# A change to a kernel

A Trainium2 kernel in raw Bass. Each change is traced through the code before it is run; then its result is given, and at the end why.

## The inputs

From the reference program:

~~~python
kernel_name = 'mk_lm_tower_d4_tok_ids512_r4_db50ca'
~~~

The reference program's inputs, by name, type and shape:

~~~text
x: int32 [16, 128]
L0_tok_token_emb_table: float32 [512, 120]
L0_tok_type_emb_table: float32 [5, 8]
L0_tok_ln_gamma: float32 [128]
L0_tok_ln_beta: float32 [128]
L0_attn_ln1_g: float32 [128]
L0_attn_ln1_b: float32 [128]
L0_attn_Wq: float32 [128, 128]
L0_attn_bq: float32 [128]
L0_attn_Wk: float32 [128, 128]
L0_attn_bk: float32 [128]
L0_attn_Wv: float32 [128, 128]
L0_attn_bv: float32 [128]
L0_attn_Wo: float32 [128, 128]
L0_attn_bo: float32 [128]
L0_attn_ln2_g: float32 [128]
L0_attn_ln2_b: float32 [128]
L0_attn_W1: float32 [128, 512]
L0_attn_b1: float32 [512]
L0_attn_W2: float32 [512, 128]
L0_attn_b2: float32 [128]
L0_ffn_Wr: float32 [128, 8]
L0_ffn_br: float32 [8]
L0_ffn_W1: float32 [8, 128, 512]
L0_ffn_b1: float32 [8, 512]
L0_ffn_W2: float32 [8, 512, 128]
L0_ffn_b2: float32 [8, 128]
L1_attn_Wq: float32 [256, 128]
L1_attn_Wk: float32 [256, 128]
L1_attn_Wv: float32 [256, 128]
L1_attn_Ww: float32 [256, 128]
L1_attn_Wbeta: float32 [8, 128]
L1_attn_bbeta: float32 [8]
L1_attn_Wg: float32 [8, 128]
L1_attn_bg: float32 [8]
L1_attn_Wo: float32 [128, 256]
L1_ffn_Wg: float32 [128, 32]
L1_ffn_W1: float32 [32, 128, 128]
L1_ffn_b1: float32 [32, 128]
L1_ffn_W2: float32 [32, 128, 128]
L1_ffn_b2: float32 [32, 128]
L2_attn_wq: float32 [128, 1024]
L2_attn_bq: float32 [1024]
L2_attn_wk: float32 [128, 1024]
L2_attn_bk: float32 [1024]
L2_attn_wv: float32 [128, 1024]
L2_attn_bv: float32 [1024]
L2_attn_score_w: float32 [256, 1]
L2_attn_score_b: float32 [1]
L2_attn_fc_w: float32 [1024, 128]
L2_attn_fc_b: float32 [128]
L2_attn_ln_g: float32 [128]
L2_attn_ln_b: float32 [128]
L2_ffn_Wr: float32 [128, 8]
L2_ffn_br: float32 [8]
L2_ffn_W1: float32 [8, 128, 128]
L2_ffn_b1: float32 [8, 128]
L2_ffn_W2: float32 [8, 128, 128]
L2_ffn_b2: float32 [8, 128]
L3_attn_Wqk: float32 [128, 256]
L3_attn_bqk: float32 [256]
L3_attn_lepe_w: float32 [128, 1, 3]
L3_attn_lepe_b: float32 [128]
L3_ffn_router_w: float32 [64, 128]
L3_ffn_bias_corr: float32 [64]
L3_ffn_Wg: float32 [64, 128, 160]
L3_ffn_Wu: float32 [64, 128, 160]
L3_ffn_Wd: float32 [64, 160, 128]
L3_ffn_sWg: float32 [128, 128]
L3_ffn_sWu: float32 [128, 128]
L3_ffn_sWd: float32 [128, 128]
~~~

## The kernel

This version passes the check below. Parts that the changes do not touch are left out, as marked.

~~~python
import math
from contextlib import ExitStack
import concourse.bass as bass
from concourse import mybir
f32 = mybir.dt.float32
f16 = mybir.dt.float16
i32 = mybir.dt.int32
u32 = mybir.dt.uint32
ALU = mybir.AluOpType
ACT = mybir.ActivationFunctionType
AX = mybir.AxisListType
T = 128
B = 16
D = 128
EPS = 1e-5
class Own:
    def __init__(self, engine, sem, first=0):
        self.engine, self.sem, self.at = engine, sem, first
# ... lines 19 to 25 left out
        self.nc, self.ctx, self.count = nc, ExitStack(), 0
    def sb(self, name, shape, dt=f32):
        return self.ctx.enter_context(self.nc.sbuf_tensor(name, shape, dt))
# ... lines 29 to 43 left out
def turns(engine, count, turn):
    with engine.Fori(0, count // 2) as i:
        for p in range(2):
            turn(2 * i + p, p)
def sequences(engine, body, ahead=None, finish=None, count=B):
    if ahead is not None:
        ahead()
    body(0, 0, True, False)
    with engine.Fori(0, count // 2 - 1) as i:
        body(2 * i + 1, 1, False, False)
        body(2 * i + 2, 0, False, False)
    body(count - 1, 1, False, True)
    if finish is not None:
        finish(count - 1)
# ... lines 58 to 69 left out
        own = s.sem(name + "_own")
# ... lines 71 to 101 left out
def constants_and_embedding(nc, W, K):
    with Space(nc) as s:
# ... lines 104 to 116 left out
        own = s.sem("emb_own")
        NTOK = D - 8
# ... lines 119 to 162 left out
        self.before = s.sb("before", [T, T])
        self.after = s.sb("after", [T, T])
# ... lines 165 to 171 left out
def causal_linear_attention_block(nc, W, K, xin, x2):
    HEADS, DH = 8, 16
    HALF = HEADS // 2
    with Space(nc) as s:
# ... lines 176 to 213 left out
        p_t, p_qk, p_v, p_n, p_at, p_o = (s.ps("a0_p_" + n, [T, 512]) for n in ("t", "qk", "v", "n", "at", "o"))
# ... lines 215 to 225 left out
        with nc.Block() as block:
# ... lines 227 to 281 left out
                def body(b, p, first, last):
                    mask(b, 0)
                    if not last:
                        low(b + 1)
                    mask(b, 1)
                    if not last:
                        elu(b + 1, 1 - p)
                        values(b + 1, 1 - p)
                    if not first:
                        finish(b - 1)
                    v.wait_ge(n_ps, b + 1)
                    chain = Own(v, own, 2 * b)
                    chain.done(nc.vector.tensor_scalar(den[:], num[:, :, DH], 1e-6, None, ALU.max))
                    chain.done(nc.vector.reciprocal(rden[:], den[:]))
                    nc.vector.tensor_tensor(at_[:].rearrange("t (h d) -> t h d", h=HEADS), num[:, :, 0:DH],
                                            per_row(rden[:], DH), ALU.mult).then_inc(at_ready, 1)
# ... lines 298 to 317 left out
                def body(b, p, first, last):
                    if not last:
                        transposed(b + 1)
                        biased(b + 1)
                    if not first:
                        finish(b - 1)
                sequences(act, body, ahead, finish)
            @block.tensor
            def _(pe):
# ... lines 327 to 358 left out
                def body(b, p, first, last):
# ... lines 360 to 380 left out
def dense_ffn_block(nc, W, K, x2):
    CH = 4
    with Space(nc) as s:
# ... lines 384 to 389 left out
        b2 = s.sb("f_b2", [T, D])
# ... lines 391 to 408 left out
        p_h = s.ps("f_p_h", [T, CH, 2, T])
        hs_ready, t_ps, h2t_ready, h_ps, hid_ready, y_ps, y_done, base_ready = (s.sem("f_" + n) for n in (
            "hs_ready", "t_ps", "h2t_ready", "h_ps", "hid_ready", "y_ps", "y_done", "base_ready"))
        with nc.Block() as block:
# ... lines 413 to 425 left out
            def _(v):
# ... lines 427 to 429 left out
                def turn(b, p):
                    v.wait_ge(y_ps, b + 1)
                    nc.vector.tensor_tensor(K.h[:, bass.ds(2 * b, 2), :], K.h[:, bass.ds(2 * b, 2), :], p_y[p][:, 0:2],
                                            ALU.add).then_inc(y_done, 1)
                turns(v, PAIRS, turn)
            @block.scalar
            def _(act):
# ... lines 437 to 439 left out
                def body(b, p, first, last):
                    for c in range(CH):
                        act.wait_ge(h_ps, 2 * b + c // 2 + 1)
                        nc.scalar.activation(hid[:, c], p_h[:, c], ACT.Relu, bias=b1[:, c:c + 1]).then_inc(hid_ready, 1)
                        if c == 1 and not last:
                            transposed(b + 1, 1 - p)
                sequences(act, body, lambda: transposed(0, 0), count=PAIRS)
            @block.tensor
            def _(pe):
# ... lines 449 to 453 left out
                def body(b, p, first, last):
                    pe.wait_ge(h2t_ready, b + 1)
                    for c in range(CH):
                        last_ = nc.tensor.matmul(p_h[:, c], w1[:, c], h2t[:, p], start=True, stop=True)
                        if c % 2:
                            last_.then_inc(h_ps, 1)
                    if not last:
                        transpose_in(b + 1, 1 - p)
                    pe.wait_ge(y_done, b + 1)
                    for u in range(2):
                        for c in range(CH):
                            pe.wait_ge(hid_ready, CH * b + c + 1)
                            last_ = nc.tensor.matmul(p_y[p][:, u], hid[:, c, u], w2[:, c], start=c == 0, stop=c == CH - 1)
                    last_.then_inc(y_ps, 1)
# ... lines 468 to 477 left out
SLOTS = 128
NTOK = B * T
class Route:
    def __init__(self, s, name, experts, picks, tiles):
        self.experts, self.picks, self.tiles = experts, picks, tiles
# ... lines 483 to 485 left out
        self.expert_of = s.sb(name + "_expert_of", [1, tiles], i32)
def router_logits_block(nc, name, K, xn, xn_dram, w_dram, experts, logits, bias_dram=None):
    Q = 4
    with Space(nc) as s:
        w = s.sb(name + "_wr", [D, experts])
        bias = s.sb(name + "_br", [T, experts])
        xt = s.sb(name + "_xt", [D, B, T])
        p_t = [s.ps(f"{name}_p_t{k}", [D, Q, T]) for k in range(B // Q)]
        p_l = [s.ps(f"{name}_p_l{k}", [T, 512]) for k in range(B // Q)]
        stored, loads, t_ps, xt_ready, l_ps = (s.sem(name + "_" + n) for n in (
# ... lines 496 to 540 left out
def sort_block(nc, name, K, route, index, chosen=None, capacity=None):
    E, P, NT = route.experts, route.picks, route.tiles
    COLS = B * E
    NB = max(1, COLS // 512)
    with Space(nc) as s:
        iota_e = s.sb(name + "_iota_e", [T, E])
        iota_row = s.sb(name + "_iota_row", [T, 256])
        iota_h = s.sb(name + "_iota_h", [T, 256], f16)
# ... lines 549 to 568 left out
        keep = s.sb(name + "_keep", [T, B, P])
        second = s.sb(name + "_second", [T, B, P])
        part_i = s.sb(name + "_part_i", [T, B, P], i32)
        lo = s.sb(name + "_lo", [T, B, P])
        hi = s.sb(name + "_hi", [T, B, P])
        R = 8
        columns = s.sb(name + "_columns", [T, 3, B * P])
        cur = s.sb(name + "_cur", [T, 2, 3, R])
        low_hot = s.sb(name + "_low_hot", [T, 2, R, SLOTS], f16)
        high_tok = s.sb(name + "_high_tok", [T, 2, R, NT], f16)
        zeros_h = s.sb(name + "_zeros_h", [T, SLOTS], f16)
        p_rank = s.ps(name + "_p_rank", [T, NB, min(512, COLS)])
# ... lines 581 to 590 stand in the diff
                g.iota(iota_e[:], pattern=[[1, E]], base=0, channel_multiplier=0,
                       allow_small_or_imprecise_dtypes=True)
                g.iota(iota_row[:], pattern=[[1, 256]], base=0, channel_multiplier=0,
                       allow_small_or_imprecise_dtypes=True)
                g.iota(iota_h[:], pattern=[[1, 256]], base=0, channel_multiplier=0,
                       allow_small_or_imprecise_dtypes=True)
                g.iota(token[:], pattern=[[T, B]], base=0, channel_multiplier=1,
                       allow_small_or_imprecise_dtypes=True)
                g.memset(zeros_h[:], 0.0)
# ... lines 600 to 605 stand in the diff
                v.wait_ge(consts, 1)
                def flat(a):
                    return a[:].rearrange("t b k -> t (b k)")
                def one_hot(k, out):
                    return nc.vector.tensor_tensor(out, per_tile(iota_e[:], B), per_row(index[:, :, k], E),
                                                   ALU.is_equal)
# ... lines 612 to 614 left out
                for k in range(P):
# ... lines 616 to 621 left out
                nc.vector.tensor_copy(sums_h[:], sums[:]).then_inc(mask_ready, 1)
                if capacity is None:
                    v.wait_ge(cnt_ps, 1)
# ... lines 625 to 630 left out
                    v.wait_ge(col_ps, 1)
                    chain.done(nc.vector.tensor_scalar(col_i[:], p_col[0:E, 0:1], float(SLOTS - 1), None, ALU.add))
                    chain.done(nc.vector.tensor_scalar(col_i[:], col_i[:], 7, None, ALU.arith_shift_right))
                    nc.vector.tensor_copy(col_f[:], col_i[:]).then_inc(col_ready, 1)
                    v.wait_ge(cum_ps, 1)
                    chain.done(nc.vector.tensor_copy(cum[:], p_col[0:E, 0:1]))
                    nc.vector.tensor_scalar(passed[:], iota_row[0:E, 0:NT], cum[:, 0:1], None,
                                            ALU.is_ge).then_inc(passed_ready, 1)
# ... lines 639 to 672 left out
                nc.vector.tensor_copy(columns[:, 0], lo[:].rearrange("t b k -> t (b k)"))
                nc.vector.tensor_copy(columns[:, 1], hi[:].rearrange("t b k -> t (b k)"))
                chain.done(nc.vector.tensor_copy(columns[:, 2].rearrange("t (b k) -> t b k", k=P), per_row(token[:], P)))
                v.sem_inc(hots_used, 2)
                def turn(i, p):
                    v.wait_ge(hots_used, i + 1)
# ... lines 679 to 686 stand in the diff
                            last.then_inc(hots, 1)
                turns(v, B * P // R, turn)
                v.wait_ge(who_ps, 1)
                nc.vector.tensor_copy(route.who[:], p_who[:, 0:NT])
            @block.tensor
            def _(pe):
                pe.wait_ge(mask_ready, 1)
# ... lines 694 to 696 left out
                if capacity is None:
                    nc.tensor.matmul(p_cnt[:, 0:E], ones_h[:], sums_h[:, B, :], start=True, stop=True).then_inc(cnt_ps, 1)
                    nc.tensor.matmul(p_col[0:E, 0:1], sums_h[:, B, :], ones_h[:, 0:1], start=True,
                                     stop=True).then_inc(col_ps, 1)
# ... lines 701 to 704 left out
                last.then_inc(rank_ps, 1)
                if capacity is None:
                    pe.wait_ge(col_ready, 1)
                    nc.tensor.matmul(p_col[0:E, 0:1], K.up_to[0:E, 0:E], col_f[:], start=True, stop=True).then_inc(cum_ps, 1)
                    pe.wait_ge(passed_ready, 1)
                    nc.tensor.matmul(p_col[0:1, 0:NT], K.ones[0:E, 0:1], passed[:], start=True, stop=True).then_inc(te_ps, 1)
                nc.tensor.matmul(p_who[:, 0:NT], zeros_h[:], iota_h[:, 0:NT], start=True, stop=False)
                def turn(i, p):
# ... lines 713 to 718 stand in the diff
                turns(pe, B * P // R, turn)
                nc.tensor.matmul(p_who[:, 0:NT], zeros_h[:], iota_h[:, 0:NT], start=False, stop=True).then_inc(who_ps, 1)
class ExpertWeights:
    def __init__(self, s, name, experts, chunks, w1, b1_t, w2, b2):
        E, CH = experts, chunks
        self.chunks = chunks
        self.w1 = s.sb(name + "_w1a", [D, E, CH * T])
        self.w2 = s.sb(name + "_w2a", [T, E, CH * D])
        self.b1 = s.sb(name + "_b1a", [T, E, CH])
        self.b2 = s.sb(name + "_b2a", [T, E, D])
        self.loads = s.sem(name + "_loads")
        self.count = 16 * (3 + CH)
        self.sources = w1, b1_t, w2, b2
    def load(self, nc):
        w1, b1_t, w2, b2 = self.sources
        with nc.Block() as block:
            @block.sync
            def _(sp):
# ... lines 737 to 741 left out
                sp.dma_start(self.b2[:].rearrange("p e n -> p (e n)"),
                             b2.rearrange("e n -> (e n)").partition_broadcast(T)).then_inc(self.loads, 16)
def expert_tiles_block(nc, name, K, route, xn_dram, o_dram, weights):
    E, NT, CH = route.experts, route.tiles, weights.chunks
    w1a, w2a, b1a, b2a = weights.w1, weights.w2, weights.b1, weights.b2
    U = 4
    TURNS = NT // U
    assert NT % (2 * U) == 0
    with Space(nc) as s:
# ... lines 751 to 758 stand in the diff
        p_h = [s.ps(f"{name}_p_h{u}", [T, 4, SLOTS]) for u in range(U)]
        stored = [s.sem(f"{name}_stored{half}") for half in range(U // 2)]
        who_ready, w_ready, t_ps, xgt_ready, h_ps, hid_ready, o_ps, ob_ready = (
            [s.sem(f"{name}_{n}{u}") for u in range(U)] for n in (
                "who_ready", "w_ready", "t_ps", "xgt_ready", "h_ps", "hid_ready", "o_ps", "ob_ready"))
        gathered = [[s.sem(f"{name}_gathered{p}_{u}") for u in range(U)] for p in range(2)]
        with nc.Block() as block:
            @block.gpsimd
            def _(g):
                for u in range(U):
                    g.sem_inc(t_ps[u], 2)
                def turn(i, p):
                    for u in range(U):
                        g.wait_ge(t_ps[u], i + 1)
                        g.tensor_copy(who2[:, p, u:u + 1], route.who[:, bass.ds(U * i + u, 1)]).then_inc(who_ready[u], 1)
                        g.wait_ge(who_ready[u], i + 1)
                        g.nop(nofuse=True)
                        g.indirect_dma_start(out=xg[:, p, u, :], out_offset=None, in_=xn_dram,
                                             in_offset=bass.IndirectOffsetOnAxis(ap=who2[:, p, u:u + 1], axis=0)
                                             ).then_inc(gathered[p][u], 16)
                turns(g, TURNS, turn)
            @block.sync
            def _(sp):
                for u in range(U):
                    sp.sem_inc(ob_ready[u], 1)
                def turn(i, p):
                    for half in range(U // 2):
                        pair = slice(2 * half, 2 * half + 2)
                        for u in (2 * half, 2 * half + 1):
                            sp.wait_ge(ob_ready[u], i + 2)
                        sp.dma_start(o_dram[bass.ds((U * i + 2 * half) * SLOTS, 2 * SLOTS), :].rearrange(
                            "(u p) c -> p u c", p=SLOTS), ob[:, pair, :]).then_inc(stored[half], 16)
                turns(sp, TURNS, turn)
                for half in range(U // 2):
                    sp.wait_ge(stored[half], 16 * TURNS + 16)
            @block.tensor
            def _(pe):
                pe.wait_ge(weights.loads, weights.count)
                def turn(i, p):
                    for u in range(U):
                        pe.wait_ge(gathered[p][u], 8 * (i - p) + 16)
                        pe.wait_ge(ob_ready[u], i + 1)
                        nc.tensor.transpose(p_t[u][:, 0], xg[:, p, u, :], K.ident[:]).then_inc(t_ps[u], 1)
                    for u in range(U):
# ... lines 803 to 809 stand in the diff
                        e = pe.value_load(route.expert_of[0:1, bass.ds(U * i + u, 1)], min_val=0, max_val=E - 1)
                        for c in range(CH):
                            pe.wait_ge(hid_ready[u], CH * i + c + 1)
                            last = nc.tensor.matmul(p_t[u][:, 3], hid[:, u, c],
                                                    w2a[:, bass.ds(e, 1), c * D:(c + 1) * D].rearrange(
                                                        "p e n -> p (e n)"), start=c == 0, stop=c == CH - 1)
                        last.then_inc(o_ps[u], 1)
                turns(pe, TURNS, turn)
            @block.scalar
            def _(act):
                def turn(i, p):
                    for u in range(U):
                        act.wait_ge(t_ps[u], i + 3)
                        nc.scalar.activation(xgt[:, u, :], p_t[u][:, 0], ACT.Copy).then_inc(xgt_ready[u], 1)
                    for u in range(U):
# ... lines 825 to 851 stand in the diff
    TURNS = B // (2 * n_seq)
    with Space(nc) as s:
        at = s.sb(name + "_at", [T, 2, R], i32)
        og = s.sb(name + "_og", [T, 2, R, D])
        at_ready = [s.sem(f"{name}_at_ready{u}") for u in range(2)]
        used = [s.sem(f"{name}_used{u}") for u in range(2)]
        got = [[s.sem(f"{name}_got{u}_{r}") for r in range(R)] for u in range(2)]
        own = s.sem(name + "_own")
        dest_c = route.dest[:].rearrange("t b k -> t (b k)")
        gate_c = route.gate[:].rearrange("t b k -> t (b k)")
        with nc.Block() as block:
            @block.gpsimd
            def _(g):
                for u in range(2):
                    g.sem_inc(used[u], 1)
                with g.Fori(0, TURNS) as i:
                    for u in range(2):
                        g.wait_ge(used[u], i + 1)
                        g.tensor_copy(at[:, u, :], dest_c[:, bass.ds((2 * i + u) * R, R)]).then_inc(at_ready[u], 1)
# ... lines 871 to 893 left out
def top1_experts(nc, W, K, name, experts, chunks, soft_gate):
    NT = 8 * -(-(NTOK // SLOTS + experts - 1) // 8)
    xn_dram = nc.dram_tensor(name + "_xn_dram", (NTOK, D), f32, kind="Internal").ap()
    o_dram = nc.dram_tensor(name + "_o_dram", (NT * SLOTS, D), f32, kind="Internal").ap()
    with Space(nc) as s:
        route = Route(s, name, experts, 1, NT)
        weights = ExpertWeights(s, name, experts, chunks, W[name + "_W1"], W[name + "_b1_t"], W[name + "_W2"],
                                W[name + "_b2"])
        with Space(nc) as s2:
# ... lines 903 to 911 left out
            own = s2.sem(name + "_own")
# ... lines 913 to 946 left out
def householder_attention(nc, W, K):
    NH, DH, PER = 8, 32, 4
    F = NH * DH
    CK = 32
# ... lines 951 to 956 left out
    with Space(nc) as s:
# ... lines 958 to 973 left out
        with Space(nc) as s2:
# ... lines 975 to 981 left out
            with nc.Block() as block:
# ... lines 983 to 1011 left out
                def _(act):
# ... lines 1013 to 1016 left out
                    def body(b, p, first, last):
                        if not last:
                            transposed(b + 1, 1 - p)
                        act.wait_ge(kv_ps, b + 1)
                        nc.scalar.activation(kv[:, b], p_kv[p][:], ACT.Copy).then_inc(kv_done, 1)
                    sequences(act, body, lambda: transposed(0, 0))
                @block.tensor
                def _(pe):
# ... lines 1025 to 1027 left out
                    def body(b, p, first, last):
                        if not last:
                            transpose_in(b + 1, 1 - p)
                        pe.wait_ge(xts_ready, b + 1)
                        pe.wait_ge(kv_done, b + 1)
                        nc.tensor.matmul(p_kv[p][:], xts[:, p], wkv[:], start=True, stop=True).then_inc(kv_ps, 1)
                        pe.wait_ge(w_done, b + 1)
                        nc.tensor.matmul(p_w[p][:, 0:F], xts[:, p], ww[:], start=True, stop=True)
                        nc.tensor.matmul(p_w[p][:, F:F + 2 * NH], xts[:, p], wbg[:], start=True,
                                         stop=True).then_inc(w_ps, 1)
# ... lines 1038 to 1055 left out
        own = s.sem("a1_own")
# ... lines 1057 to 1081 left out
def diagonal_products(nc, s, K, wn, bg, wt, diag_dram):
    NH, DH, PER, CK = 8, 32, 4, 32
    NC = T // CK
    with Space(nc) as s:
# ... lines 1086 to 1088 left out
        p_t = [s.ps(f"a1d_p_t{u}", [T, 4, T]) for u in range(2)]
        p_d = s.ps("a1d_p_d", [T, PER, 512])
        pd = p_d[:, :, 0:2 * CK].rearrange("t j (g i) -> t j g i", g=2)
        ws_ready, bws_ready, t_ps, wts_ready, d_ps, neg_ready, kept, stored = (s.sem("a1d_" + n) for n in (
            "ws_ready", "bws_ready", "t_ps", "wts_ready", "d_ps", "neg_ready", "kept", "stored"))
        with nc.Block() as block:
# ... lines 1095 to 1132 left out
            def _(pe):
# ... lines 1134 to 1140 left out
                def body(b, p, first, last):
                    if not last:
                        transposes(b + 1, 1 - p)
                    pe.wait_ge(neg_ready, b + 2)
                    pe.wait_ge(wts_ready, b + 1)
                    pe.nop(nofuse=True)
                    for c in range(NC):
                        t = slice(CK * c, CK * c + CK)
                        for g in range(2):
                            for j in range(PER):
                                r = slice(DH * j, DH * j + DH)
                                last_ = nc.tensor.matmul(pd[t, j, g], wts[r, p, 2 + g, t], wts[r, p, g, t], start=True,
                                                         stop=True)
                    last_.then_inc(d_ps, 1)
# ... lines 1155 to 1164 left out
def invert_diagonal_blocks(nc, K, diag_dram, inv_dram):
    CK = 32
    NC = T // CK
    HALF = CK // 2
    with Space(nc) as s:
# ... lines 1170 to 1172 left out
        low_in, inv_made, own, stored, done = (s.sem("a1i_" + n) for n in (
# ... lines 1174 to 1205 left out
def solve_and_attend(nc, W, K, wkv, wq, wo, head_rows, xt, kv, wn, bg, wt, inv_dram):
    NH, DH, PER, CK = 8, 32, 4, 32
    NC = T // CK
    ST = 2 * NC
    with Space(nc) as s:
        w_cur = s.sb("a1s_w", [T, 2, T])
        bw_bd = s.sb("a1s_bw_bd", [T, 2, PER, T])
        qkv = s.sb("a1s_qkv", [T, 2, 3, T])
        q_bd = s.sb("a1s_q_bd", [T, 2, 2, PER, T])
        lo = s.sb("a1s_lo", [T, 2, 2, PER, T])
# ... lines 1216 to 1225 left out
        p_l = s.ps("a1s_p_l", [T, PER, T])
# ... lines 1227 to 1230 left out
        p_o = s.ps("a1s_p_o", [T, 4, T])
# ... lines 1232 to 1236 left out
        o_ps, at_ready, att_ps, att_ready, h_ps, h_done = (s.sem("a1s_" + n) for n in (
            "o_ps", "at_ready", "att_ps", "att_ready", "h_ps", "h_done"))
        with nc.Block() as block:
# ... lines 1240 to 1275 left out
            def _(v):
# ... lines 1277 to 1295 left out
                def body(b, p, first, last):
# ... lines 1297 to 1317 left out
                    v.wait_ge(o_ps, b + 1)
# ... lines 1319 to 1322 left out
                sequences(v, body, lambda: products(0, 0, True), finish)
            @block.scalar
            def _(act):
                def step(b, k):
                    c, x = divmod(k, 2)
                    t = slice(CK * c, CK * c + CK)
                    act.wait_ge(ch_ps[1], ST * b + k + 1)
                    nc.scalar.activation((uu if x else rr)[t, 1], p_c[1][t, x], ACT.Copy).then_inc(ch_done[1], 1)
                def project(n, r, first):
                    if not first:
                        act.wait_ge(a_ps[r], n)
                    act.wait_ge(qkv_ps[r], n + 1)
# ... lines 1335 to 1341 stand in the diff
                def products(n, p, first):
                    for r in range(2):
                        project(n, r, first)
                    for r in range(2):
                        low(n, p, r)
                def body(b, p, first, last):
# ... lines 1348 to 1366 left out
                    for r in range(2):
                        act.wait_ge(ut_ps[r], b + 1)
                        nc.scalar.activation(ut[:, r], p_c[r][:, 2], ACT.Copy, scale=-1.0).then_inc(ut_ready[r], 1)
                sequences(act, body, lambda: products(0, 0, True), finish)
            @block.tensor
            def _(pe):
# ... lines 1373 to 1378 left out
                    last.then_inc(qkv_ps[r], 1)
                def low(n, r, first):
                    pe.wait_ge(w_ready[r], n + 1)
# ... lines 1382 to 1388 stand in the diff
                        pe.wait_ge(b_ready[0], n + 1)
                    elif not early:
                        pe.wait_ge(c_ready[0], n - 1)
                    nc.tensor.matmul(p_b[:], qkv[:, r, 2], bw_bd[:, r], start=True, stop=True).then_inc(b_ps[r], 1)
                def queries(n, p, r, early):
# ... lines 1394 to 1396 left out
                    elif not early:
# ... lines 1398 to 1406 left out
                def right_side(b, p, c, first):
                    t = slice(CK * c, CK * c + CK)
                    for r in range(2):
                        if c == 0:
                            pe.wait_ge(k_ready[r], b + 1)
                            pe.wait_ge(b_ready[r], b + 1)
                            pe.wait_ge(l_ready[r], b + 1)
# ... lines 1414 to 1454 left out
                def body(b, p, first, last):
# ... lines 1456 to 1505 left out
def capacity_experts(nc, W, K):
    E, P = 32, 2
    CAP = math.ceil(1.25 * NTOK * P / E)
    REST = CAP - SLOTS
    NT = 2 * E
# ... lines 1511 to 1513 left out
    with Space(nc) as s:
        route = Route(s, name, E, P, NT)
# ... lines 1516 to 1518 left out
        with Space(nc) as s2:
# ... lines 1520 to 1525 left out
            own = s2.sem(name + "_own")
# ... lines 1527 to 1559 left out
        own = s.sem(name + "_own2")
# ... lines 1561 to 1572 left out
def capacity_tiles_block(nc, name, K, route, xn_dram, o_dram, weights, rest):
    E = route.experts
    w1a, w2a, b1a, b2a = weights.w1, weights.w2, weights.b1, weights.b2
    CAP = SLOTS + rest
    U = 4
    TURNS = E // U
    with Space(nc) as s:
# ... lines 1580 to 1586 stand in the diff
        p_o = [s.ps(f"{name}_p_o{u}", [SLOTS, 4, D]) for u in range(U)]
        who_ready, w_ready, t_ps, xgt_ready, h_ps, hid_ready, o_ps, ob_ready, stored = (
            [s.sem(f"{name}_{n}{u}") for u in range(U)] for n in (
                "who_ready", "w_ready", "t_ps", "xgt_ready", "h_ps", "hid_ready", "o_ps",
                "ob_ready", "stored"))
        gathered, gathered_rest = ([[s.sem(f"{name}_{n}{p}_{u}") for u in range(U)] for p in range(2)]
                                   for n in ("gathered", "gathered_rest"))
        with nc.Block() as block:
            @block.gpsimd
            def _(g):
                for u in range(U):
                    g.sem_inc(t_ps[u], 2)
                def turn(i, p):
                    for u in range(U):
                        g.wait_ge(t_ps[u], i + 1)
                        g.tensor_copy(who2[:, p, u], route.who[:, bass.ds((U * i + u) * 2, 2)]).then_inc(who_ready[u], 1)
                        g.wait_ge(who_ready[u], i + 1)
                        g.nop(nofuse=True)
                        g.indirect_dma_start(out=xg[:, p, u, 0, :], out_offset=None, in_=xn_dram,
                                             in_offset=bass.IndirectOffsetOnAxis(ap=who2[:, p, u, 0:1], axis=0)
                                             ).then_inc(gathered[p][u], 16)
                        g.indirect_dma_start(out=xg[0:rest, p, u, 1, :], out_offset=None, in_=xn_dram,
                                             in_offset=bass.IndirectOffsetOnAxis(ap=who2[0:rest, p, u, 1:2], axis=0)
                                             ).then_inc(gathered_rest[p][u], 16)
                turns(g, TURNS, turn)
            @block.sync
            def _(sp):
                def turn(i, p):
                    for u in range(U):
                        row = (U * i + u) * CAP
                        sp.wait_ge(ob_ready[u], i + 1)
                        sp.dma_start(o_dram[bass.ds(row, SLOTS), :], ob[:, u, 0, :]).then_inc(stored[u], 16)
                        sp.dma_start(o_dram[bass.ds(row + SLOTS, rest), :], ob[0:rest, u, 1, :]).then_inc(stored[u], 16)
                turns(sp, TURNS, turn)
                for u in range(U):
                    sp.wait_ge(stored[u], 32 * TURNS + 32)
            @block.tensor
            def _(pe):
                pe.wait_ge(weights.loads, weights.count)
                def turn(i, p):
                    for u in range(U):
                        pe.wait_ge(gathered[p][u], 8 * (i - p) + 16)
                        pe.wait_ge(gathered_rest[p][u], 8 * (i - p) + 16)
                        nc.tensor.transpose(p_t[u][:, 0:SLOTS], xg[:, p, u, 0, :], K.ident[:])
                        nc.tensor.transpose(p_t[u][:, SLOTS:CAP], xg[0:rest, p, u, 1, :],
                                            K.ident[0:rest, 0:rest]).then_inc(t_ps[u], 1)
# ... lines 1633 to 1639 stand in the diff
                        w2 = w2a[:, bass.ds(U * i + u, 1), :].rearrange("p e n -> p (e n)")
                        nc.tensor.matmul(p_o[u][0:SLOTS, 0], hid[:, u, 0:SLOTS], w2, start=True, stop=True)
                        nc.tensor.matmul(p_o[u][0:rest, 1], hid[:, u, SLOTS:CAP], w2, start=True,
                                         stop=True).then_inc(o_ps[u], 1)
                turns(pe, TURNS, turn)
            @block.scalar
            def _(act):
                act.wait_ge(weights.loads, weights.count)
                def turn(i, p):
                    for u in range(U):
                        act.wait_ge(t_ps[u], i + 3)
                        nc.scalar.activation(xgt[:, u, :], p_t[u][:, 0:CAP], ACT.Copy).then_inc(xgt_ready[u], 1)
                    for u in range(U):
                        act.wait_ge(h_ps[u], i + 1)
                        nc.scalar.activation(hid[:, u, :], p_t[u][:, 256:256 + CAP], ACT.Relu,
                                             bias=b1a[:, bass.ds(U * i + u, 1), 0]).then_inc(hid_ready[u], 1)
                turns(act, TURNS, turn)
            @block.vector
            def _(v):
# ... lines 1659 to 1676 stand in the diff
        xn = s.sb("a2_xn", [T, B, D])
        layer_norm_block(nc, "a2_ln", K.h, xn)
        wv = s.sb("a2_wv", [D, NH, D])
# ... lines 1680 to 1691 left out
        p_o = s.ps("a2_p_o", [T, 512])
        p_y = [s.ps(f"a2_p_y{n}", [T, 4, D]) for n in range(4)]
        loads, x_ps, xs_ready, v_ps, vs_ready, o_ps, at_ready, y_ps, pick_ready, base_ready, own = (
            s.sem("a2_" + n) for n in ("loads", "x_ps", "xs_ready", "v_ps", "vs_ready", "o_ps", "at_ready", "y_ps",
# ... lines 1696 to 1755 left out
def rope_attention(nc, W, K):
    NH, DH = 16, 8
    PAIRS = B // 2
    with Space(nc) as s:
# ... lines 1760 to 1783 left out
        p_t = s.ps("a3_p_t", [D, 4, T])
# ... lines 1785 to 1787 left out
        p_o = s.ps("a3_p_o", [T, 2, D])
        p_z = s.ps("a3_p_z", [T, 512])
        p_l = s.ps("a3_p_l", [T, 2, D])
        zz = p_z[:, 0:2 * NH].rearrange("t (u h) -> t u h", u=2)
        loads, diag_ready, pads, xs_ready, xt_ps, xp_ready, qk_ps, neg_ready, exp_ready, qk_ready, ro_ready, kv_ps, \
            kvm_ready, qt_ps, qt_ready, o_ps, done, own_a, own_b, base_ready = (s.sem("a3_" + n) for n in (
# ... lines 1794 to 1800 left out
        with nc.Block() as block:
# ... lines 1802 to 1824 left out
            def _(v):
# ... lines 1826 to 1850 left out
                def body(b, p, first, last):
# ... lines 1852 to 1879 left out
            def _(act):
# ... lines 1881 to 1889 left out
                def body(b, p, first, last):
                    if not last:
                        transposed(b + 1, 1 - p)
                    act.wait_ge(qt_ps, b + 1)
                    nc.scalar.activation(qt[:], p_t[:], ACT.Copy).then_inc(qt_ready, 1)
                    if not last:
                        exponential(b + 1)
# ... lines 1897 to 1953 left out
        p_t = [s.ps(f"{name}_p_t{u}", [D, 4, T]) for u in range(2)]
# ... lines 1955 to 1957 left out
        xs_ready, xt_ps, xt_ready, gu_ps, sg_ready, hid_ready, y_ps, done = (
            [s.sem(f"{name}_{n}{u}") for u in range(2)] for n in (
                "xs_ready", "xt_ps", "xt_ready", "gu_ps", "sg_ready", "hid_ready", "y_ps", "done"))
        TURNS = B // 4
# ... lines 1962 to 2012 left out
def grouped_router_block(nc, name, W, K, xn, xn_dram, route, index, scores):
    E, P, G, KEEP = route.experts, route.picks, 8, 4
    PER = E // G
# ... lines 2016 to 2026 left out
        corr_in, iota_ready, exp_ready, own = (s.sem(name + "_" + n) for n in ("corr_in", "iota_ready", "exp_ready", "own"))
# ... lines 2028 to 2076 left out
def gated_tiles_block(nc, name, K, route, xn_dram, o_dram, wgu, wd0, wd1, wgu_in, wd_in, H):
    E, NT = route.experts, route.tiles
    REST = H - T
    U = 4
    TURNS = NT // U
# ... lines 2082 to 2085 left out
        xgt = s.sb(name + "_xgt", [D, U, SLOTS])
# ... lines 2087 to 2089 left out
        ob = s.sb(name + "_ob", [SLOTS, U, D])
        p_t = [s.ps(f"{name}_p_t{u}", [T, 4, SLOTS]) for u in range(U)]
        p_h = [s.ps(f"{name}_p_h{u}", [SLOTS, 512]) for u in range(U)]
        stored = [s.sem(f"{name}_stored{v}") for v in range(U // 2)]
        who_ready, t_ps, xgt_ready, h_ps, sg_ready, hid_ready, ht_ps, ht_ready, o_ps, ob_ready = (
            [s.sem(f"{name}_{n}{u}") for u in range(U)] for n in (
                "who_ready", "t_ps", "xgt_ready", "h_ps", "sg_ready", "hid_ready", "ht_ps", "ht_ready",
                "o_ps", "ob_ready"))
# ... lines 2098 to 2103 left out
                def turn(i, p):
                    for u in range(U):
                        g.wait_ge(t_ps[u], i + 1)
                        g.tensor_copy(who2[:, p, u:u + 1], route.who[:, bass.ds(U * i + u, 1)]).then_inc(who_ready[u], 1)
                        g.wait_ge(who_ready[u], i + 1)
                        g.nop(nofuse=True)
                        g.indirect_dma_start(out=xg[:, p, u, :], out_offset=None, in_=xn_dram,
                                             in_offset=bass.IndirectOffsetOnAxis(ap=who2[:, p, u:u + 1], axis=0)
                                             ).then_inc(gathered[p][u], 16)
# ... lines 2113 to 2144 left out
                def turn(i, p):
                    for u in range(U):
                        act.wait_ge(t_ps[u], i + 3)
                        nc.scalar.activation(xgt[:, u, :], p_t[u][:, 0], ACT.Copy).then_inc(xgt_ready[u], 1)
                    for u in range(U):
                        act.wait_ge(h_ps[u], i + 1)
                        nc.scalar.activation(sg[:, u, :], p_h[u][:, 0:H], ACT.Silu).then_inc(sg_ready[u], 1)
                    for u in range(U):
                        act.wait_ge(ht_ps[u], i + 1)
                        nc.scalar.activation(ht[:, u, 0], p_t[u][:, 1], ACT.Copy)
                        nc.scalar.activation(ht[0:REST, u, 1], p_t[u][0:REST, 2], ACT.Copy).then_inc(ht_ready[u], 1)
# ... lines 2156 to 2162 left out
                def turn(i, p):
                    for u in range(U):
                        v.wait_ge(sg_ready[u], i + 1)
                        nc.vector.tensor_tensor(hid[:, u, :], sg[:, u, :], p_h[u][:, H:2 * H],
                                                ALU.mult).then_inc(hid_ready[u], 1)
                    for u in range(U):
                        v.wait_ge(o_ps[u], i + 1)
                        v.wait_ge(stored[u // 2], 16 * i + 16)
                        nc.vector.tensor_copy(ob[:, u, :], p_t[u][:, 3]).then_inc(ob_ready[u], 1)
# ... lines 2172 to 2174 left out
                def turn(i, p):
                    for half in range(U // 2):
                        pair = slice(2 * half, 2 * half + 2)
                        for u in (2 * half, 2 * half + 1):
                            sp.wait_ge(ob_ready[u], i + 2)
                        sp.dma_start(o_dram[bass.ds((U * i + 2 * half) * SLOTS, 2 * SLOTS), :].rearrange(
                            "(u p) c -> p u c", p=SLOTS), ob[:, pair, :]).then_inc(stored[half], 16)
# ... lines 2182 to 2184 left out
def grouped_experts(nc, W, K):
    E, P, H = 64, 6, 160
    NT = 8 * -(-(NTOK * P // SLOTS + E - 1) // 8)
# ... lines 2188 to 2191 left out
        route = Route(s, name, E, P, NT)
# ... lines 2193 to 2212 left out
        own = s.sem(name + "_own")
# ... lines 2214 to 2280 left out
~~~

## The check

Each version is built for the chip and then run in the instruction-level simulator with its race detector on. The run must end, and the outputs must be finite and agree with the reference within bounds. A version can fail by a data race, a semaphore race, a deadlock, NaN or inf, wrong values, a read of memory that it has not written, or a refusal by the build. The simulator fills memory that was never written with NaN and refuses most reads of bytes that still belong to an earlier tile.

## Change 1, to the kernel above

~~~diff
--- before.py
+++ after.py
@@ -581,10 +581,10 @@
         p_cnt = s.ps(name + "_p_cnt", [T, 512])
         p_col = s.ps(name + "_p_col", [T, 512])
         p_who = s.ps(name + "_p_who", [T, 512])
-        consts, mask_ready, rank_ps, cnt_ps, col_ps, col_ready, cum_ps, passed_ready, te_ps, cur_ready, hots, hots_used, \
+        consts, mask_ready, rank_ps, cnt_ps, col_ps, col_ready, cum_ps, passed_ready, te_ps, cur_ready, hots, lows, hots_used, \
             who_ps, own, filled = (s.sem(name + "_" + n) for n in (
                 "consts", "mask_ready", "rank_ps", "cnt_ps", "col_ps", "col_ready", "cum_ps", "passed_ready",
-                "te_ps", "cur_ready", "hots", "hots_used", "who_ps", "own", "filled"))
+                "te_ps", "cur_ready", "hots", "lows", "hots_used", "who_ps", "own", "filled"))
         with nc.Block() as block:
             @block.gpsimd
             def _(g):
@@ -600,6 +600,15 @@
                 g.memset(sums[:, 0, :], 0.0)
                 g.tensor_copy(before_h[:], K.before[:])
                 g.tensor_copy(ones_h[:], K.ones[:]).then_inc(consts, 1)
+                def turn(i, p):
+                    g.wait_ge(cur_ready, i + 1)
+                    g.nop(nofuse=True)
+                    for r in range(R):
+                        last = g.tensor_scalar(low_hot[:, p, r], iota_h[:, 0:SLOTS], cur[:, p, 0, r:r + 1], None,
+                                               ALU.is_equal)
+                        if r % (R // 2) == R // 2 - 1:
+                            last.then_inc(lows, 1)
+                turns(g, B * P // R, turn)
             @block.vector
             def _(v):
                 chain = Own(v, own)
@@ -679,8 +688,6 @@
                     nc.vector.tensor_copy(cur[:, p], columns[:, :, bass.ds(i * R, R)]).then_inc(cur_ready, 1)
                     v.wait_ge(cur_ready, i + 1)
                     for r in range(R):
-                        nc.vector.tensor_scalar(low_hot[:, p, r], iota_h[:, 0:SLOTS], cur[:, p, 0, r:r + 1], None,
-                                                ALU.is_equal)
                         last = nc.vector.tensor_scalar(high_tok[:, p, r], iota_h[:, 0:NT], cur[:, p, 1, r:r + 1],
                                                        cur[:, p, 2, r:r + 1], ALU.is_equal, ALU.mult)
                         if r % (R // 2) == R // 2 - 1:
@@ -713,6 +720,7 @@
                     for r in range(R):
                         if r % (R // 2) == 0:
                             pe.wait_ge(hots, 2 * i + r // (R // 2) + 1)
+                            pe.wait_ge(lows, 2 * i + r // (R // 2) + 1)
                         last = nc.tensor.matmul(p_who[:, 0:NT], low_hot[:, p, r], high_tok[:, p, r], start=False,
                                                 stop=False)
                     last.then_inc(hots_used, 1)
@@ -751,8 +759,9 @@
         who2 = s.sb(name + "_who2", [SLOTS, 2, U], i32)
         xg = s.sb(name + "_xg", [SLOTS, 2, U, D])
         xgt = s.sb(name + "_xgt", [D, U, SLOTS])
-        w1b = s.sb(name + "_w1b", [D, U, CH * T])
-        b1b = s.sb(name + "_b1b", [T, U, CH])
+        w1b = s.sb(name + "_w1b", [D, 2, U, CH * T])
+        b1b = s.sb(name + "_b1b", [T, 2, U, CH])
+        b2b = s.sb(name + "_b2b", [T, 2, U, D])
         hid = s.sb(name + "_hid", [T, U, CH, SLOTS])
         ob = s.sb(name + "_ob", [SLOTS, U, D])
         p_t = [s.ps(f"{name}_p_t{u}", [T, 4, SLOTS]) for u in range(U)]
@@ -803,7 +812,7 @@
                         pe.wait_ge(w_ready[u], i + 1)
                         pe.wait_ge(xgt_ready[u], i + 1)
                         for c in range(CH):
-                            last = nc.tensor.matmul(p_h[u][:, c], w1b[:, u, c * T:(c + 1) * T], xgt[:, u, :],
+                            last = nc.tensor.matmul(p_h[u][:, c], w1b[:, p, u, c * T:(c + 1) * T], xgt[:, u, :],
                                                     start=True, stop=True)
                         last.then_inc(h_ps[u], 1)
                     for u in range(U):
@@ -825,27 +834,30 @@
                         act.wait_ge(h_ps[u], i + 1)
                         for c in range(CH):
                             nc.scalar.activation(hid[:, u, c], p_h[u][:, c], ACT.Relu,
-                                                 bias=b1b[:, u, c:c + 1]).then_inc(hid_ready[u], 1)
+                                                 bias=b1b[:, p, u, c:c + 1]).then_inc(hid_ready[u], 1)
                 turns(act, TURNS, turn)
             @block.vector
             def _(v):
                 for half in range(U // 2):
                     v.sem_inc(stored[half], 16)
                 v.wait_ge(weights.loads, weights.count)
-                def turn(i, p):
-                    experts = [v.value_load(route.expert_of[0:1, bass.ds(U * i + u, 1)], min_val=0, max_val=E - 1)
-                               for u in range(U)]
-                    for u in range(U):
-                        nc.vector.tensor_copy(b1b[:, u, :], b1a[:, bass.ds(experts[u], 1), :].rearrange("p e k -> p (e k)"))
-                        nc.vector.tensor_copy(w1b[:, u, :], w1a[:, bass.ds(experts[u], 1), :].rearrange("p e n -> p (e n)")
+                def fetch(n, p, early):
+                    for u in range(U):
+                        if not early:
+                            v.wait_ge(ob_ready[u], n)
+                        e = v.value_load(route.expert_of[0:1, bass.ds(U * n + u, 1)], min_val=0, max_val=E - 1)
+                        nc.vector.tensor_copy(b1b[:, p, u, :], b1a[:, bass.ds(e, 1), :].rearrange("p e k -> p (e k)"))
+                        nc.vector.tensor_copy(b2b[:, p, u, :], b2a[:, bass.ds(e, 1), :].rearrange("p e n -> p (e n)"))
+                        nc.vector.tensor_copy(w1b[:, p, u, :], w1a[:, bass.ds(e, 1), :].rearrange("p e n -> p (e n)")
                                               ).then_inc(w_ready[u], 1)
-                    for u in range(U):
-                        v.wait_ge(o_ps[u], i + 1)
-                        v.wait_ge(stored[u // 2], 16 * i + 16)
-                        nc.vector.tensor_tensor(ob[:, u, :], p_t[u][:, 3],
-                                                b2a[:, bass.ds(experts[u], 1), :].rearrange("p e n -> p (e n)"),
-                                                ALU.add).then_inc(ob_ready[u], 1)
-                turns(v, TURNS, turn)
+                def body(b, p, first, last):
+                    if not last:
+                        fetch(b + 1, 1 - p, first)
+                    for u in range(U):
+                        v.wait_ge(o_ps[u], b + 1)
+                        v.wait_ge(stored[u // 2], 16 * b + 16)
+                        nc.vector.tensor_tensor(ob[:, u, :], p_t[u][:, 3], b2b[:, p, u, :], ALU.add).then_inc(ob_ready[u], 1)
+                sequences(v, body, lambda: fetch(0, 0, True), count=TURNS)
 def combine_block(nc, name, K, route, o_dram, n_seq):
     P = route.picks
     R = n_seq * P
@@ -1335,7 +1347,7 @@
                     nc.scalar.activation(qkv[:, r], p_q[:, 0:3], ACT.Copy).then_inc(qkv_ready[r], 1)
                 def low(n, p, r):
                     act.wait_ge(l_ps[r], n + 1)
-                    nc.scalar.activation(lo[:, p, r], p_l[:], ACT.Copy, scale=-1.0).then_inc(l_ready[r], 1)
+                    nc.scalar.activation(lo[:, p, r, :, CK:T], p_l[:, :, CK:T], ACT.Copy, scale=-1.0).then_inc(l_ready[r], 1)
                 def finish(b):
                     act.wait_ge(att_ps, b + 1)
                     nc.scalar.activation(att[:], p_o[:, 2:4], ACT.Copy).then_inc(att_ready, 1)
@@ -1382,7 +1394,7 @@
                     pe.wait_ge(bw_ready[r], n + 1)
                     if r or not first:
                         pe.wait_ge(l_ready[1 - r], n + r)
-                    nc.tensor.matmul(p_l[:], w_cur[:, r], bw_bd[:, r], start=True, stop=True).then_inc(l_ps[r], 1)
+                    nc.tensor.matmul(p_l[:, :, CK:T], w_cur[:, r], bw_bd[:, r, :, CK:T], start=True, stop=True).then_inc(l_ps[r], 1)
                 def keys(n, r, early):
                     pe.wait_ge(qkv_ready[r], n + 1)
                     if r:
@@ -1580,7 +1592,7 @@
         who2 = s.sb(name + "_who2", [SLOTS, 2, U, 2], i32)
         xg = s.sb(name + "_xg", [SLOTS, 2, U, 2, D])
         xgt = s.sb(name + "_xgt", [D, U, CAP])
-        w1b = s.sb(name + "_w1b", [D, U, T])
+        w1b = s.sb(name + "_w1b", [D, 2, U, T])
         hid = s.sb(name + "_hid", [T, U, CAP])
         ob = s.sb(name + "_ob", [SLOTS, U, 2, D])
         p_t = [s.ps(f"{name}_p_t{u}", [D, 512]) for u in range(U)]
@@ -1633,7 +1645,7 @@
                     for u in range(U):
                         pe.wait_ge(w_ready[u], i + 1)
                         pe.wait_ge(xgt_ready[u], i + 1)
-                        nc.tensor.matmul(p_t[u][:, 256:256 + CAP], w1b[:, u, :], xgt[:, u, :], start=True,
+                        nc.tensor.matmul(p_t[u][:, 256:256 + CAP], w1b[:, p, u, :], xgt[:, u, :], start=True,
                                          stop=True).then_inc(h_ps[u], 1)
                     for u in range(U):
                         pe.wait_ge(hid_ready[u], i + 1)
@@ -1659,18 +1671,21 @@
                 for u in range(U):
                     v.sem_inc(stored[u], 32)
                 v.wait_ge(weights.loads, weights.count)
-                def turn(i, p):
-                    for u in range(U):
-                        nc.vector.tensor_copy(w1b[:, u, :], w1a[:, bass.ds(U * i + u, 1), :].rearrange("p e n -> p (e n)")
+                def fetch(n, p):
+                    for u in range(U):
+                        nc.vector.tensor_copy(w1b[:, p, u, :], w1a[:, bass.ds(U * n + u, 1), :].rearrange("p e n -> p (e n)")
                                               ).then_inc(w_ready[u], 1)
-                    for u in range(U):
-                        v.wait_ge(o_ps[u], i + 1)
-                        v.wait_ge(stored[u], 32 * i + 32)
-                        b2 = b2a[:, bass.ds(U * i + u, 1), :].rearrange("p e n -> p (e n)")
+                def body(b, p, first, last):
+                    if not last:
+                        fetch(b + 1, 1 - p)
+                    for u in range(U):
+                        v.wait_ge(o_ps[u], b + 1)
+                        v.wait_ge(stored[u], 32 * b + 32)
+                        b2 = b2a[:, bass.ds(U * b + u, 1), :].rearrange("p e n -> p (e n)")
                         nc.vector.tensor_tensor(ob[:, u, 0, :], p_o[u][:, 0], b2, ALU.add)
-                        nc.vector.tensor_tensor(ob[0:rest, u, 1, :], p_o[u][0:rest, 1], b2a[0:rest, bass.ds(U * i + u, 1), :]
+                        nc.vector.tensor_tensor(ob[0:rest, u, 1, :], p_o[u][0:rest, 1], b2a[0:rest, bass.ds(U * b + u, 1), :]
                                                 .rearrange("p e n -> p (e n)"), ALU.add).then_inc(ob_ready[u], 1)
-                turns(v, TURNS, turn)
+                sequences(v, body, lambda: fetch(0, 0), count=TURNS)
 def layer2_attention(nc, W, K):
     NH = 8
     with Space(nc) as s:
~~~

### Trace

1. The diff, in order.
 - `sort_block`: new semaphore `lows`. GpSimd gets a loop writing `low_hot[:, p, r]` from `iota_h` and `cur`. VectorE loses that write. TensorE adds a wait on `lows`.
 - `expert_tiles_block`: `w1b` and `b1b` gain a parity dimension and `b2b` is new. TensorE and ScalarE index by `p`. VectorE goes from `turns` to `sequences`, with `fetch` one turn ahead.
 - `solve_and_attend`: `lo` and `p_l` are limited to columns `CK:T`.
 - `capacity_tiles_block`: `w1b` gains a parity dimension, with the same look-ahead but no wait in `fetch`.

2. Names in `sort_block`. Both tuples place `lows` between `hots` and `hots_used`, so names and targets still match one to one. One more semaphore is small against the 256 on the core, of which some are reserved.

3. Does GpSimd read `cur` only after it is written? VectorE does `tensor_copy(cur[:, p], ...).then_inc(cur_ready, 1)` once a turn. GpSimd waits `cur_ready >= i + 1`, so turn 0 needs 1 and turn 1 needs 2. VectorE alone is seen to increment it. If VectorE is a turn ahead, the value is i+2, but that copy went to the other parity.

4. Can VectorE overwrite `cur[:, p]` while GpSimd reads it? VectorE turn i waits `hots_used >= i + 1`, with 2 added up front, so TensorE turns 0..i-2 are complete. TensorE turn i-2 waited for `lows` at 2(i-2)+1 and 2(i-2)+2. The second increment sits on r=7. Each Q7 core takes its instructions in FIFO order and completion needs all eight cores, so r=0..6 are finished on every core too. For i=2, VectorE needs 3, hence TensorE turn 0, hence `lows >= 2`. The overwrite is ordered.

5. Can GpSimd overwrite `low_hot[:, p]` while TensorE reads it? GpSimd turn i starts after `cur_ready >= i + 1`, raised after VectorE passed `hots_used >= i + 1`, so TensorE turn i-2 is complete. The same chain closes this.

6. Are the early GpSimd writes visible to its own loop? `iota_h` comes from `g.iota`. The Trainium skill warns that consecutive Pool instructions are no barrier between Q7 cores. Here each core reads its own partitions, and further, `cur_ready` rises only after VectorE's `v.wait_ge(consts, 1)`, signalled by GpSimd's last setup copy. A completed chain stands between them.

7. Do the counts fit? R=8 gives two `lows` per turn. P=1 has 2 turns, P=2 has 4 and P=6 has 12, all even for `turns`. At P=1, turn 1, TensorE waits for 3 and 4, and GpSimd has produced 4. GpSimd waits only on `cur_ready`, VectorE on TensorE's turn two back, and TensorE on both producers of the current turn. No cycle appears. The operands are SBUF only: fp16 input, a [P,1] fp32 scalar and fp16 output, the form VectorE used. No stated rule bars it, although the printed code has no other GpSimd `tensor_scalar`.

8. `expert_tiles_block` parity. NT is a multiple of 8, so TURNS is even, and at least 4 since NT is at least 16. `sequences` runs body(0,0), then (2i+1,1) and (2i+2,0), then (TURNS-1,1). TensorE and ScalarE use p = turn mod 2. `fetch(0,0)` fills parity 0, body 0 fetches turn 1 into parity 1, and body 1 fetches turn 2 into parity 0. The last body fetches nothing. With TURNS=6, turns 0..5 are each fetched once, and `w_ready[u]` reaches 6 against TensorE's last wait of 6.

9. Can `fetch(2, 0)` overwrite turn 0's weights still in use? In body 1 it waits `ob_ready[u] >= 2`: 1 from SyncE and 1 from VectorE's add of turn 0. That add followed `o_ps[u] >= 1`. The increment is on a TensorE matmul after `hid_ready`, which follows ScalarE's read of `b1b`, which follows `h_ps` on the `w1b` matmul. So `w1b`, `b1b` and `b2b` of turn 0 are all finished with. In general the wait is n, with n-1 adds complete.

10. Can that wait be met by the wrong increments? When VectorE reaches it, only n-1 of its adds have been issued, so value n needs all of them plus SyncE's one. SyncE's increment also precedes TensorE's first `pe.wait_ge(ob_ready[u], i + 1)`. No ambiguity, and no deadlock, because everything awaited is already issued.

11. Is `b2b` complete before the add reads it on VectorE? The DRAIN does not make same-engine read-after-write safe, so a semaphore path is needed. The `b2b` copy precedes the `w1b` copy in VectorE's FIFO, that copy raises `w_ready`, TensorE waits for it, and VectorE waits `o_ps[u] >= b + 1`. The path exists. The `b1b` read runs through `h_ps` likewise.

12. Space and registers. `w1b` grows by 2·CH KiB and `b2b` takes 4 KiB per partition. CH and E are in left-out lines, so no total can be formed. `value_load` is now emitted 16 times statically instead of 8 on VectorE; the Trainium skill does not say how registers are freed.

13. `solve_and_attend`: does anything read `lo[..., 0:CK]`? `p_l` has row `s` from `w_cur` and column `t` from `bw_bd`. Columns 0..31 belong to chunk 0, which has no earlier chunk to subtract. The reader in `right_side` is left out. `p_l` and `lo` are restricted alike, 4×96 = 384 fp32 columns, within one bank. The printed ScalarE read takes exactly the columns written, so no stale PSUM is read there. `start=True` still clears the bank's bits.

14. `capacity_tiles_block`: `fetch` has no wait. Body b writes parity 1-p, last read by TensorE in turn b-1. Before that VectorE completed body b-1, with `v.wait_ge(o_ps[u], b)` for every u. That matmul comes after turn b-1's `w1b` matmul in TensorE's in-order stream and after `hid_ready`. For b=1, `fetch(2, 0)` follows `o_ps[u] >= 1` for all four. Eight turns make body 0, six in the loop and body 7. `stored` keeps its 32·b+32 form, so `ob` is guarded as earlier.

15. Weighing. No printed line yields a fault. The riskiest new access is the `b2b` and `w1b` overwrite of the other parity, closed by `v.wait_ge(ob_ready[u], n)` together with `o_ps`. GpSimd's `low_hot` write is closed by `cur_ready` behind `hots_used`. What remains open is the unseen reader of `lo` at chunk 0 and, less so, space or registers. The version is expected to pass.

Verdict before the run: it passes the check (chance of passing: 81 in 100).

### Result

The version failed with a data race.

~~~text
PsumBankConflict: PSUM bank conflict (core 0): PE WRITE(L1_ffn_x_p_o0) and the earlier DVE READ(L1_ffn_x_p_o0) both use PSUM bank 4, partitions 0-31, and nothing orders them: the earlier instruction is DVE instruction #1136 and engine PE is only synchronized with DVE instructions through #1134.
Prior Instruction I-6739 : DVE TensorTensor out=[dt.float32@L1_ffn_x_ob_set+128:[[1024, 32], [1, 128]]] in=[dt.float32@L1_ffn_x_p_o0_set+128:[[512, 32], [1, 128]], dt.float32@L1_ffn_b2a_set:[[4096, 32], [1, 128]]] op=AluOpType.add  update:S[L1_ffn_x_ob_ready0]++1
Current Instruction I-6584 :  PE Matmult out=[dt.float32@L1_ffn_x_p_o0_set:[[512, 128], [1, 128]]] in=[dt.float32@L1_ffn_w2a_set:R[PE_tmp_6582][[4096, 128], [1, 128]], dt.float32@L1_ffn_x_hid_set:[[640, 128], [1, 128]]] start_tensor_calc=True stop_tensor_calc=True tile_size=(128, 128) tile_position=(0, 0) 
~~~

## Trying a fix

The message pairs DVE #1136, the add of `p_o[0]`'s 32 `rest` rows that raises `ob_ready0`, with TensorE's next 128-row matmul into bank 4. TensorE knows VectorE only through #1134. In `capacity_tiles_block`, body 0 issues four copies of `fetch(1, 1)`, then two adds for u=0, which makes #1134 the last copy and #1136 the second add. Earlier, turn i+1's `w_ready` copies followed turn i's adds, so `pe.wait_ge(w_ready[u], i + 1)` protected `p_o`. Putting `fetch(b + 1, 1 - p)` first removed that order; steps 9, 10 and 14 check other buffers. TensorE needs its own wait for the previous add. `expert_tiles_block` has it, `pe.wait_ge(ob_ready[u], i + 1)` with SyncE's initial increment. Copying that before the `p_o` matmuls keeps the look-ahead.

~~~diff
--- before.py
+++ after.py
@@ -1624,8 +1624,10 @@
             @block.sync
             def _(sp):
+                for u in range(U):
+                    sp.sem_inc(ob_ready[u], 1)
                 def turn(i, p):
                     for u in range(U):
                         row = (U * i + u) * CAP
-                        sp.wait_ge(ob_ready[u], i + 1)
+                        sp.wait_ge(ob_ready[u], i + 2)
                         sp.dma_start(o_dram[bass.ds(row, SLOTS), :], ob[:, u, 0, :]).then_inc(stored[u], 16)
                         sp.dma_start(o_dram[bass.ds(row + SLOTS, rest), :], ob[0:rest, u, 1, :]).then_inc(stored[u], 16)
@@ -1650,4 +1652,5 @@
                     for u in range(U):
                         pe.wait_ge(hid_ready[u], i + 1)
+                        pe.wait_ge(ob_ready[u], i + 1)
                         w2 = w2a[:, bass.ds(U * i + u, 1), :].rearrange("p e n -> p (e n)")
                         nc.tensor.matmul(p_o[u][0:SLOTS, 0], hid[:, u, 0:SLOTS], w2, start=True, stop=True)
~~~

Turn i's `p_o` matmuls now need SyncE's one plus i adds, so all earlier reads of that bank are finished. Turn 0 needs only the initial increment. Add i follows `o_ps[u] >= i + 1`, hence after TensorE's wait, so no semaphore race or cycle appears; SyncE's threshold moves to i + 2. No memory is added. The remaining risk is a fault in a later part of the change, such as `expert_tiles_block`, or an unseen reader of `lo`. Chance of passing: 85 in 100.

The patched version passed the check.

The pass confirms that the missing order on `p_o` was the fault, and no second one shows; the two hunks were not tested apart, and the patched version was not run on a chip. The patch cures it: each `u` waits only for its own earlier adds, and `fetch` stays one turn ahead. What the wait forbids is the overlap of a `p_o[u]` write with the previous turn's adds on that bank. "body 0" is an inference, since the message gives no turn.

## Why change 1 failed

The rule comes from the Trainium skill's PSUM page: two engines in one bank and quadrant need an order, whichever columns they touch. Before the change it was borrowed from VectorE's program order, because turn i+1's `w_ready` increments came behind turn i's adds. On a chip overlap gives `PSUM_COLLISION` and wrong reads, and a late add could read overwritten sums.

The trace in hindsight. Step 14 left out the deciding buffer. It closed `capacity_tiles_block` on `w1b` ("`fetch` has no wait") and on `stored` guarding `ob`, and never asked what keeps TensorE's next write off `p_o[u]`. Listing TensorE's waits before the `p_o` matmul would have shown it: `w_ready[u]` was the only one raised by VectorE, and its increment now precedes the adds.

Step 10 had the contrast in hand. It quoted `pe.wait_ge(ob_ready[u], i + 1)` in `expert_tiles_block`, which orders the reuse of `p_t[u]` after the add there. Steps 9 and 10 used `ob_ready` only for the weights and for semaphore ambiguity; the missing counterpart in the capacity block went unnoticed. The patched version supplies it.

Step 15's "No printed line yields a fault" is false. The counts in steps 7, 8 and 14 hold. The open points that step 15 ranked, the reader of `lo` and space or registers, are not what the message reports.

To carry over. When a producer's copies are moved ahead of its reads on the same engine, list every wait elsewhere that was met by the copies' semaphore and check whether it also stood for the reads that used to come before the copies; here it guarded a PSUM bank's reuse.
